# A change to a kernel

A Trainium2 kernel in raw Bass for eight cores. Each change is traced through the code before it is run; then its result is given, and at the end why.

## The inputs

From the reference program:

~~~python
kernel_name = 'mk_hybrid_d1_jaxref_1024_317c5b'
~~~

The reference program's inputs, by name, type and shape, before any split over the cores:

~~~text
L0_attn_a_x: float32 [8, 2048, 1024]
L0_attn_a_q_proj_weight: float32 [1024, 1024]
L0_attn_a_k_proj_weight: float32 [1024, 1024]
L0_attn_a_v_proj_weight: float32 [1024, 1024]
L0_attn_a_o_proj_weight: float32 [1024, 1024]
L0_attn_b_Wq: float32 [1024, 1024]
L0_attn_b_Wv: float32 [1024, 1024]
L0_attn_b_Wg: float32 [1024, 1024]
L0_attn_b_Wo: float32 [1024, 1024]
L0_attn_b_beta: float32 [16]
L0_attn_b_ln_gamma: float32 [1024]
L0_attn_b_ln_beta: float32 [1024]
L0_ffn_gw1: float32 [256, 1024]
L0_ffn_gb1: float32 [256]
L0_ffn_gw2: float32 [8, 256]
L0_ffn_gb2: float32 [8]
L0_ffn_qWm: float32 [1024, 1024]
L0_ffn_qU: float32 [8, 1024, 16]
L0_ffn_qS: float32 [8, 16]
L0_ffn_qV: float32 [8, 16, 1024]
L0_ffn_qb: float32 [1024]
L0_ffn_kWm: float32 [1024, 1024]
L0_ffn_kU: float32 [8, 1024, 16]
L0_ffn_kS: float32 [8, 16]
L0_ffn_kV: float32 [8, 16, 1024]
L0_ffn_kb: float32 [1024]
L0_ffn_vWm: float32 [1024, 1024]
L0_ffn_vU: float32 [8, 1024, 16]
L0_ffn_vS: float32 [8, 16]
L0_ffn_vV: float32 [8, 16, 1024]
L0_ffn_vb: float32 [1024]
L0_ffn_oWm: float32 [1024, 1024]
L0_ffn_oU: float32 [8, 1024, 16]
L0_ffn_oS: float32 [8, 16]
L0_ffn_oV: float32 [8, 16, 1024]
L0_ffn_ob: float32 [1024]
~~~

## The kernel

This version passes the check below. Parts that the changes do not touch are left out, as marked.

~~~python
import numpy as np
import ml_dtypes
import concourse.bass as bass
import concourse.mybir as mybir
from concourse.bass_utils import run_bass_kernel_spmd
F32 = mybir.dt.float32
BF16 = mybir.dt.bfloat16
AF = mybir.ActivationFunctionType
ALU = mybir.AluOpType
AX = mybir.AxisListType
D = 1024
T = 2048
ND = 8
NT = 16
NP = 8
DH = 64
CH = 512
EPS = 1e-5
ASCALE = float(DH) ** -0.5
NRING = 6
FFN = ("f1", "f2")
class Grp:
    def __init__(self, kind, L, args, n, w, by="v", gap=0):
        self.kind, self.L, self.args = kind, L, args
        self.n, self.w, self.by, self.gap = n, w, by, gap
        self.f = self.rel = self.bank = None
        self.before = None
class Cyc:
    def __init__(self, g, tk, last):
        self.g, self.tk, self.last = g, tk, last
        self.tiles = []
        self.pv = self.dn = None
class Att:
    def __init__(self, L, h, p, n):
        self.L, self.h, self.p = L, h, p
        self.n = n
        self.gi = None
class Plan:
    def __init__(self):
        self.steps = []
        self.at = {}
        self.nf = self.nv = self.na = 0
        self.nt = self.ncy = self.nd = self.ng = 0
        self.tick = 0
        self.later = []
        self.banks = [7]
        self.turn = 0
        self.bank_user = {}
        self.cnt = {}
        self.raws = {}
        self.norms = []
    def step(self, *a):
        self.steps.append(a)
    def count(self, name, key=None, n=1):
        self.cnt[name] = self.cnt.get(name, 0) + n
        if key is not None:
            self.at[key] = self.cnt[name]
        return self.cnt[name]
    def delay(self, d, key, *a):
        self.later.append((self.tick + d, key, a))
    def flush(self, upto=None, key=None):
        keep = []
        for due, k, a in self.later:
            if (upto is not None and due <= upto) or (key is not None and k == key):
                self.special(a)
            else:
                keep.append((due, k, a))
        self.later = keep
# ... lines 69 to 81 left out
    def advance(self):
        self.tick += 1
        self.flush(upto=self.tick)
    def begin(self, grp):
        bank = self.banks[self.turn % len(self.banks)]
        self.turn += 1
        grp.bank = bank
        grp.before = self.bank_user.get(bank)
        self.bank_user[bank] = grp
        self.nf += 1
        grp.f = self.nf
        self.at[("f", grp.kind, grp.L) + grp.args] = grp.f
    def atoms(self, grp, i0, i1):
        if i0 == 0:
            if grp.kind == "T":
                self.flush(key=("ln", grp.L, grp.args[0]))
            self.begin(grp)
        self.step("F", grp, i0, i1)
        if i1 == grp.n:
            if grp.by == "v":
                self.nv += 1
                grp.rel = self.nv
                self.at[("v", grp.kind, grp.L) + grp.args] = grp.rel
            else:
                self.na += 1
                grp.rel = self.na
                self.at[("a", grp.kind, grp.L) + grp.args] = grp.rel
            self.step("fe", grp)
            self.after(grp)
    def after(self, grp):
        L, k, a = grp.L, grp.kind, grp.args
# ... lines 113 to 134 left out
        elif k in ("EK", "EQ", "EO") and a[-1] == 1:
            self.raw_next(L, grp.rel)
    def raw_next(self, L, rel):
        if self.raws[L]:
            self.step("rl", L, self.raws[L].pop(0), rel)
    def xl(self, L, t):
        if L in FFN:
            self.count("ob", ("ob", L, t))
        self.step("xl", L, t)
    def norm(self, L, t):
        self.count("ln1", ("ln1", L, t))
        self.step("ln1", L, t)
        self.delay(1, ("ln", L, t), "rs", L, t)
        self.delay(2, ("ln", L, t), "ln2", L, t)
    def dense(self, items):
        for it in items:
            if isinstance(it, Grp):
                self.atoms(it, 0, it.n)
                self.advance()
            else:
                self.do(it)
    def do(self, st):
        self.step(*st)
    def snap(self):
        return (self.nf, self.nv, self.na)
def build_plan():
    P = Plan()
    def o_items(L, tiles, by="v"):
        out = []
        for i, t in enumerate(tiles):
            if t == 0:
                out += [("xl", L, x) for x in range(3)]
            out.append(Grp("O", L, (t, 0), ND, 1.0))
            if L != "f2" and i > 1:
                out.append(Grp("T", L, (tiles[i - 2],), ND, 0.35, by))
            out.append(Grp("O", L, (t, 1), ND, 1.0))
        if L != "f2":
            out += [Grp("T", L, (x,), ND, 0.35, by) for x in tiles[-2:]]
        return out
    def kq_items(L, h, p, k_ch, extra=()):
        out = []
        ek, eq = [], []
        if L in FFN:
            if k_ch and p + 1 < NP:
                ek = [Grp("EK", L, (p + 1, i), 4, 0.35) for i in range(2)]
            nh, np_ = (h, p + 1) if p + 1 < NP else (h + 1, 0)
            if nh < 2:
                eq = [Grp("EQ", L, (nh, np_, i), 4, 0.35) for i in range(2)]
        elif (h, p) != (1, NP - 1):
            nx = (h, p + 1) if p + 1 < NP else (1, 0)
            out += [("wl", L, "K") + nx, ("wl", L, "Q") + nx]
        ks = [Grp("K", L, (p, ch), ND, 1.0) for ch in k_ch]
        qs = [Grp("Q", L, (h, p, cl), ND, 1.0) for cl in range(2)]
        nk = [Grp("NK", L, (p, ch // 2), 2, 1.0, gap=2) for ch in k_ch[::2]]
        nq = Grp("NQ", L, (h, p), 2, 1.0, gap=2)
        for g in nk + [nq]:
            P.at[("nid", g.kind, L) + g.args] = len(P.norms)
            P.norms.append(g)
        if len(ks) == 4:
            out += ks[:3] + [nk[0], ks[3]] + ek + [qs[0], nk[1], qs[1]] + eq + [nq]
        elif len(ks) == 2:
            out += ks + [qs[0], nk[0], qs[1], nq]
        else:
            out += qs + eq + list(extra) + [nq]
        return out
    def do(st):
        if st[0] == "xl":
            P.xl(st[1], st[2])
        elif st[0] == "wl":
            P.count("wl" + st[2], st)
            P.step("wl", st)
        else:
            P.step(*st)
    P.do = do
    def attention(L, h, jobs):
        P.banks, P.turn = [7], 0
        P.step("att_on", P.nv, P.na)
        if h == 1:
            P.at[("base", L)] = P.nf
        causal = L == "a"
        cyc = []
        for p in range(NP):
# ... lines 217 to 221 left out
            for tk in range(n):
                c = Cyc(g, tk, tk == n - 1)
                for cl in range(2):
                    j = tk - 8 * h - 4 * cl
                    s = 128 * j if causal and j > 0 else 0
                    if s < CH:
                        P.nt += 1
                        c.tiles.append((cl, s, causal and j >= 0, P.nt))
                P.ncy += 1
                c.pv = P.ncy
                P.at[("cyc", P.nt)] = c
                for (_, _, _, ti) in c.tiles:
                    P.at[("tile", ti)] = c
                cyc.append(c)
        per = len(cyc) // NP
        queue = []
        for items, by in jobs:
            for it in items:
                queue.append((it, min(by * per - 2, len(cyc) - 1), (by - 1) * per))
        wleft = [sum(it.w * it.n for it, b, _ in queue if isinstance(it, Grp) and b <= k)
                 for k in range(len(cyc))]
        done_w = 0.0
        credit = 0.0
        qi, ai, done_k = 0, 0, -9
        def fill(k, must):
            nonlocal qi, ai, done_w, credit, done_k
            while qi < len(queue):
                it, by, early = queue[qi]
                if not isinstance(it, Grp):
                    P.do(it)
                    qi += 1
                    continue
                if credit <= 0 and not must:
                    return
                if it.kind == "Q" and k < early:
                    return
                if ai == 0 and k < done_k + it.gap and not must:
                    return
                a1 = it.n if must else min(it.n, ai + max(1, int(credit / it.w + 0.999)))
                P.atoms(it, ai, a1)
                credit -= (a1 - ai) * it.w
                done_w += (a1 - ai) * it.w
                ai = a1
                if ai == it.n:
                    qi, ai, done_k = qi + 1, 0, k
                    return
        pend = []
        def close(c):
            P.step("PV", c)
            pend.append(c)
            if len(pend) == 2 or c.last:
                P.nd += 1
                for x in pend:
                    x.dn = P.nd
                P.step("D", list(pend))
                pend.clear()
            if c.last:
                P.flush(key="gn")
                P.step("ge", c.g, c)
                P.count("cx", ("cx", L, h, c.g.p))
                for i in range(10):
                    P.delay(1 + i * min(c.g.n - 2, 10) // 10, "gn", "gn", c.g, i)
        for k, c in enumerate(cyc):
            P.step("S", c)
            P.step("E", c)
            if any(m for _, _, m, _ in c.tiles):
                for (_, _, m, ti) in c.tiles:
                    if m:
                        P.count("mk", ("mk", ti))
                P.step("mk", c)
            rate = 0.0
            for k2 in range(k, len(cyc)):
                need = wleft[k2] - done_w
                if need > 0:
                    rate = max(rate, need / (k2 - k + 1))
            credit = min(credit, 0.0) + rate
            back = credit / 2 if rate > 5.0 else 0.0
            credit -= back
            fill(k, False)
            if k > 0:
                close(cyc[k - 1])
            credit += back
            if back:
                fill(k, False)
            while qi < len(queue) and queue[qi][1] <= k:
                fill(k, True)
            P.advance()
        close(cyc[-1])
        P.flush(key="gn")
        while qi < len(queue):
            fill(len(cyc), True)
    P.banks, P.turn = [7, 0, 1, 2, 3], 0
    do(("wl", "a", "K", 0, 0))
# ... lines 315 to 318 left out
    def do_x(st):
        if st[0] == "norm":
            P.norm("x", st[1])
        else:
            do(st)
    P.do = do_x
    kq = {(g.kind,) + g.args: g for g in kq_items("a", 0, 0, (0, 1)) if isinstance(g, Grp)}
    items = [("norm", 0), ("norm", 1)]
# ... lines 327 to 336 left out
    P.flush(upto=P.tick + 5)
    jobs = []
# ... lines 339 to 348 left out
    P.flush(upto=P.tick + 5)
    jobs = []
# ... lines 351 to 355 left out
    P.flush(upto=P.tick + 5)
    def tail(L):
        P.banks, P.turn = [7, 0, 1, 2, 3], 0
        P.step("att_off", P.nt, P.nv)
        P.dense(o_items(L, list(range(8, NT)), "a"))
        P.flush(upto=P.tick + 5)
    def ffn(L):
# ... lines 363 to 368 left out
        P.raws[L] = seq
# ... lines 370 to 382 left out
        items = []
# ... lines 384 to 391 left out
        P.flush(upto=P.tick + 5)
        jobs = []
        for p in range(1, NP):
            jobs.append((kq_items(L, 0, p, (0, 1, 2, 3)), p))
        jobs.append((kq_items(L, 1, 0, ()), NP))
        attention(L, 0, jobs)
        P.flush(upto=P.tick + 5)
        jobs = []
        P.count("ol", ("ol", L))
        P.step("o_load", L)
        eo = []
        for blk in range(ND):
            eo.append([Grp("EO", L, (blk, j), 1, 1.0) for j in range(2)])
        for p in range(1, NP):
            jobs.append((kq_items(L, 1, p, (), eo[2 * p - 2] + eo[2 * p - 1] if p <= 4 else ()), p))
        jobs.append((o_items(L, list(range(8))), NP))
        attention(L, 1, jobs)
        P.flush(upto=P.tick + 5)
    def b_layer():
        P.step("b_load", P.ncy, P.nd)
        tail("f1")
        P.step("b_begin")
        P.banks, P.turn = [7, 0, 1, 2, 3, 4, 5, 6], 0
        for c in range(4):
            items = []
            for d in range(ND):
                items += [Grp("bv", "b", (c, d), ND, 1.0), Grp("bq", "b", (c, d), ND, 1.0)]
                items += [("ysq", c, d)]
            P.dense(items)
            P.dense([Grp("bs", "b", (c, 0), ND, 1.0), Grp("bs", "b", (c, 1), ND, 1.0)])
            P.step("bst", c)
            P.dense([Grp("bg", "b", (c, d), ND, 1.0, "a") for d in range(ND)])
            if c == 1:
                P.step("o_load", "b")
            if c >= 1:
                its = o_items("b", list(range(4 * c - 4, 4 * c)))
                q = 0
                for it in its:
                    if isinstance(it, Grp) and it.kind == "O":
                        P.count("ba", ("ba", c, q))
                        P.step("bap", c, q)
                        q += 1
                    P.dense([it])
            else:
                for d in range(ND):
                    P.count("ba", ("ba", c, d))
                    P.step("bap", c, d)
    def b_tail():
        P.dense(o_items("b", list(range(12, NT)), "a"))
        P.flush(upto=P.tick + 5)
    ffn("f1")
    b_layer()
    ffn("f2")
    tail("f2")
    return P
def _mk_consts():
    identb = np.eye(128, dtype=np.float32).astype(ml_dtypes.bfloat16)
    ones = np.ones((128, 128), dtype=ml_dtypes.bfloat16)
    p = np.arange(128)[:, None]
    f = np.arange(128)[None, :]
    tri = (f >= p).astype(np.float32)
    tri2 = np.concatenate([tri, tri], axis=1).astype(ml_dtypes.bfloat16)
    selp = np.zeros((128, 8), dtype=np.float32)
    for q in range(128):
        selp[q, q // 16] = 1.0
    return dict(IDENTB=identb, ONES=ones, TRI=tri2, SELP=selp)
ARENA = {"x": ("XB", None), "a": ("XA", "XB"), "f1": ("XB", "XA"),
         "b": ("XA", "XB"), "f2": ("XB", "XA")}
NEXT = {"x": "a", "a": "f1", "f1": "b", "b": "f2"}
SRC = {"x": "xin", "a": "xin", "f1": "Xs", "b": "Xs", "f2": "Xs"}
DST = {"a": "Xs", "f1": "Xs", "b": "Xs", "f2": "y"}
class Eng:
    def __init__(self, eng):
        self.e = eng
        self.seen = {}
    def wait_ge(self, sem, v):
        if v and v > self.seen.get(sem.name, 0):
            self.seen[sem.name] = v
            self.e.wait_ge(sem, v)
def build_program():
    nc = bass.Bass("TRN2", target_bir_lowering=False)
    P = build_plan()
    at = P.at
    dr = {}
    def din(name, shape, dtype=F32):
        dr[name] = nc.dram_tensor(name, shape, dtype, kind="ExternalInput")
# ... lines 478 to 501 left out
    dr["y"] = nc.dram_tensor("y", [T, D], F32, kind="ExternalOutput")
    dr["Xs"] = nc.dram_tensor("Xs", [T, D], F32, kind="Internal")
    def sb(name, shape, dt):
        return nc.alloc_sbuf_tensor(name, shape, dt)
    XA = sb("XA", [128, 16384], BF16)
    XB = sb("XB", [128, 16384], BF16)
    KT = sb("KT", [128, 16384], BF16)
    VT = sb("VT", [128, 16384], BF16)
    W1 = sb("W1", [128, 8192], BF16)
    ARE = {"XA": XA, "XB": XB}
    IDENTB = sb("IDENTBs", [128, 128], BF16)
    ONES = sb("ONESs", [128, 128], BF16)
    TRI = sb("TRIs", [128, 256], BF16)
    SELP = sb("SELPs", [128, 8], F32)
    CST = sb("CST", [128, 64], F32)
    FBQ, FBK = CST[:, 0:8], CST[:, 8:16]
    GB1, GB2 = CST[:, 16:18], CST[:, 18:26]
    FS = CST[:, 26:30]
    BETA, GAM, BET = CST[:, 30:38], CST[:, 38:46], CST[:, 46:54]
    EPSC = CST[:, 54:55]
    GW2 = sb("GW2s", [128, 16], F32)
    LAM = sb("LAM", [128, 8], F32)
    CAR = sb("CAR", [128, 8], F32)
    SM = sb("SM", [128, 96], F32)
    PWR = sb("PWR", [128, 2], F32)
    NEGC = sb("NEGC", [128, 16], F32)
    KMX = sb("KMX", [128, 32], F32)
    ONESF = sb("ONESF", [128, 1], F32)
    STT = [sb(f"STT{i}", [128, 12], F32) for i in range(2)]
    MV = [sb(f"MV{i}", [128, 2], F32) for i in range(2)]
    RSD = [sb(f"RSD{i}", [128, 2], F32) for i in range(2)]
    MISC = sb("MISC", [128, 29 * 1024], BF16)
    mo = [0]
    def misc(n):
        a = MISC[:, mo[0]:mo[0] + n]
        mo[0] += n
        return a
    RING = [misc(1024) for _ in range(NRING)]
    QT = [misc(1024) for _ in range(2)]
    KS = misc(1024)
    QS = misc(1024)
    RAWB = [misc(2048) for _ in range(2)]
    RAW = [a.bitcast(F32) for a in RAWB]
    LVT = {x: misc(1024) for x in "kqv"}
    LU = {x: misc(1024) for x in "kqv"}
    LVT["o"], LU["o"] = LVT["v"], LU["v"]
    SQ = misc(2048)
    DN = misc(1024).bitcast(F32)
    PVF = [misc(1024).bitcast(F32) for _ in range(2)]
    RB = [misc(1024).bitcast(F32) for _ in range(2)]
    OB = misc(2048).bitcast(F32)
# ... lines 553 to 555 left out
    VB = MISC[:, 4096:6144].bitcast(F32)
    ACC = {"a": MISC[:, 17408:19456].bitcast(F32), "b": MISC[:, 20480:22528].bitcast(F32)}
    YB = [[MISC[:, i * 4096 + d * 512:i * 4096 + (d + 1) * 512] for d in range(ND)]
          for i in range(2)]
    YQ = [MISC[:, 8192 + d * 512:8192 + (d + 1) * 512] for d in range(ND)]
    ST = [MISC[:, 12288 + i * 1024:12288 + (i + 1) * 1024].bitcast(F32) for i in range(2)]
    BM = [MISC[:, 14336 + i * 1024:14336 + (i + 1) * 1024].bitcast(F32) for i in range(4)]
    Z1 = [MISC[:, 18432 + i * 1024:18432 + (i + 1) * 1024].bitcast(F32) for i in range(2)] + PVF
    GT = [[VT[:, 8192 + i * 4096 + d * 512:8192 + i * 4096 + (d + 1) * 512]
           for d in range(ND)] for i in range(2)]
    BW = {"bv": KT[:, 0:8192], "bq": KT[:, 8192:16384], "bg": VT[:, 0:8192]}
    PSD = [nc.alloc_psum_tensor(f"psd{i}", [128, 1024], F32) for i in range(2)]
    PSX = [nc.alloc_psum_tensor(f"psx{i}", [128, 512], F32) for i in range(4)]
    BK = [PSD[0][:, 0:512], PSD[0][:, 512:1024], PSD[1][:, 0:512], PSD[1][:, 512:1024],
          PSX[0][:], PSX[1][:], PSX[2][:], PSX[3][:]]
    PVB = [BK[4], BK[5]]
    DENB = BK[6]
    def xcol(name, dt, t0, n):
        o = (t0 // 1024) * 8192 + dt * 1024 + t0 % 1024
        return ARE[name][:, o:o + n]
    def xt(L, dt, t0, n):
        return xcol(ARENA[L][0], dt, t0, n)
    def ctx(L, dt, t0, n):
        return xcol(ARENA[L][1], dt, t0, n)
    def xo(L, t):
        base = (8192 if L == "x" else 0) + (t % 3) * 2048
        return ARE[ARENA[L][0]][:, base:base + 2048].bitcast(F32)
    def xn(L, t):
        base = (8192 if L == "x" else 0) + 6144 + (t % 2) * 1024
        return ARE[ARENA[L][0]][:, base:base + 1024]
    sem = nc.alloc_semaphore
    sSC, sPV, sDN, sFL = sem("t_score"), sem("t_pv"), sem("t_den"), sem("t_grp")
    aEX, aGE, aYQ, aGT, aBS = (sem("s_exp"), sem("s_grp"),
                                         sem("s_ysq"), sem("s_gate"), sem("s_bst"))
    vFE, vGE, vCX, vLN, vXN, vPR, vGT, vBS, vBA, vSF = (
        sem("v_grp"), sem("v_pvout"), sem("v_ctx"), sem("v_stat"), sem("v_xn"), sem("v_pool"),
        sem("v_gate"), sem("v_bst"), sem("v_bap"), sem("v_self"))
    gMK, gSQ, gOB = sem("g_mask"), sem("g_sq"), sem("g_ob")
    dXL = [sem(f"d_xl{i}") for i in range(3)]
    dXS = [sem(f"d_xs{i}") for i in range(3)]
    dRW = [sem(f"d_raw{i}") for i in range(6)]
    dWL = {"V": sem("d_wv"), "O": sem("d_wo"), "K": [sem("d_wk0"), sem("d_wk1")],
           "Q": [sem("d_wq0"), sem("d_wq1")]}
    dCO, dLR, dOL, dGL = sem("d_const"), sem("d_lr"), sem("d_ol"), sem("d_gl")
    dID = sem("d_ident")
    dBW = [sem(f"d_bw{d}") for d in range(ND)]
    sGA = sem("t_gate")
    gPR, gZ, aZ = sem("g_pool"), sem("g_z"), sem("s_z")
    gNG, gRS, gSF = sem("g_guard"), sem("g_rstd"), sem("g_self")
    aLM = sem("s_lam")
    aSF = sem("s_self")
    consts = [(ONES[:], "ONES"), (TRI[:], "TRI"), (SELP[:], "SELP"),
              (FBQ, "fbq"), (FBK, "fbk"), (GB1, "gb1"), (GB2, "gb2"), (FS, "fS"),
              (BETA, "bbeta"), (GAM, "bgam"), (BET, "bbet"), (GW2[:], "gw2"), (OB, "fbo")]
    NCO = 16 * len(consts)
    dv = {}
    n = {"xl": [0] * 3, "xs": [0] * 3}
    for st in P.steps:
        if st[0] == "xl":
            s_ = st[2] % 3
            n["xl"][s_] += 16
            dv[("xl", st[1], st[2])] = n["xl"][s_]
        elif st[0] == "xs":
            s_ = st[2] % 3
            n["xs"][s_] += 16
            dv[("xs", st[1], st[2])] = n["xs"][s_]
    xs_end = n["xs"]
    rawslot, rawval = {}, {}
    cntr = [0] * 6
# ... lines 625 to 627 left out
    for st in P.steps:
# ... lines 629 to 639 left out
    def rawplace(L, s_):
        if s_ < 2:
            return RAW[s_]
        o = 8192 + (s_ - 2) * 2048
        return ARE[ARENA[L][1]][:, o:o + 2048].bitcast(F32)
    def raw(key):
        return rawplace(key[0], rawslot[key])
    NGV, NGA = 16, 3
    def gate_v(L, n_):
        return (at[("gate", L)] - 1) * NGV + n_
    with nc.Block("main") as blk:
        @blk.tensor
        def _(t_):
# ... lines 653 to 655 left out
            def operands(g):
# ... lines 657 to 678 left out
                elif k in ("K", "Q"):
# ... lines 680 to 683 left out
                    else:
                        h = (a[1] // 2) if k == "K" else a[0]
                        p = a[0] if k == "K" else a[1]
                        n_ = at[("wl", L, k, h, p)]
                        t.wait_ge(dWL[k][(n_ - 1) % 2], 16 * ((n_ - 1) // 2 + 1))
                elif k == "NK":
                    t.wait_ge(gSQ, at[("sqk", L, a[0], 2 * a[1] + 1)])
# ... lines 691 to 698 left out
                elif k == "O":
                    if L == "b":
                        c = a[0] // 4
                        t.wait_ge(vBA, at[("ba", c, 7)])
                        t.wait_ge(dWL["O"], 32)
                    else:
# ... lines 705 to 712 left out
                elif k == "bs":
                    if a[1] == 0:
                        t.wait_ge(vFE, at[("v", "bq", "b", a[0], 7)])
                    else:
                        t.wait_ge(aYQ, 8 * a[0] + 8)
# ... lines 718 to 763 left out
            for st in P.steps:
                if st[0] == "F":
# ... lines 766 to 768 left out
                    for i in range(st[2], st[3]):
                        if g.kind in ("bv", "bq", "bg") and g.args[0] == 0 and i == 0:
                            t.wait_ge(dBW[g.args[1]], 48)
                        ins = atom(g, i)
                    if st[3] == g.n:
                        ins.then_inc(sFL, 1)
                elif st[0] == "att_on":
                    t.wait_ge(vFE, st[1])
# ... lines 777 to 829 left out
                elif st[0] == "gate":
                    L = st[1]
# ... lines 832 to 836 left out
                    t.wait_ge(vSF, 2)
                    t.wait_ge(gPR, at[("pr", src, NT - 1)])
                    for dt in range(ND):
                        ins = mm(BK[4][:, 16 + dt:17 + dt], ACC[src][:, dt * 128:(dt + 1) * 128], ONESF[:],
# ... lines 841 to 855 left out
        def _(s_):
# ... lines 857 to 863 left out
            for st in P.steps:
# ... lines 865 to 880 left out
                elif st[0] == "fe" and st[1].by == "a":
                    g = st[1]
                    L, a = g.L, g.args
                    s.wait_ge(sFL, g.f)
                    if g.kind == "T":
                        nx = NEXT[L]
                        src = BK[g.bank].bitcast(BF16).rearrange("p (a n) -> p a n", a=ND)
                        o = (a[0] // 8) * 8192 + (a[0] % 8) * 128
                        dst = ARE[ARENA[nx][0]][:, (a[0] // 8) * 8192:(a[0] // 8 + 1) * 8192].rearrange(
                            "p (a n) -> p a n", a=ND)[:, :, (a[0] % 8) * 128:(a[0] % 8 + 1) * 128]
                        s_.copy(dst, src).then_inc(aGE, 1)
                    elif g.kind == "bg":
                        c, d = a
                        if c >= 2:
                            s.wait_ge(vBA, at[("ba", c - 2, d)])
                        s_.activation(GT[c % 2][d], BK[g.bank], AF.Silu).then_inc(aGE, 1)
                elif st[0] == "b_begin":
                    s_.activation(LAM[:], BETA, AF.Sigmoid).then_inc(aLM, 1)
                elif st[0] == "ysq":
                    _, c, d = st
                    s.wait_ge(vFE, at[("v", "bq", "b", c, d)])
                    if c >= 1:
                        s.wait_ge(sFL, at[("f", "bs", "b", c - 1, 1)])
                    s_.activation(YQ[d], YB[c % 2][d], AF.Square).then_inc(aYQ, 1)
                elif st[0] == "bap":
                    _, c, d = st
                    s.wait_ge(gZ, at[("ba", c, d)])
                    s_.activation(Z1[d % 4], Z1[d % 4], AF.Identity, bias=BET[:, d:d + 1],
                                  scale=GAM[:, d:d + 1]).then_inc(aZ, 1)
                elif st[0] == "bst":
                    c = st[1]
                    s.wait_ge(vBS, 2 * c + 1)
                    s_.activation(BM[1], BM[1], AF.Ln, bias=EPSC).then_inc(aSF, 1)
                    nself[0] += 1
                    s.wait_ge(aSF, nself[0])
                    s_.activation(BM[2], BM[1], AF.Exp, scale=-0.5).then_inc(aBS, 1)
                elif st[0] == "gate":
                    L = st[1]
# ... lines 919 to 926 left out
        def _(v_):
# ... lines 928 to 931 left out
            gn_at = {}
            def chain(ins):
                nself[0] += 1
                ins.then_inc(vSF, 1)
            def join():
                v.wait_ge(vSF, nself[0])
            chain(v_.memset(EPSC, EPS))
            chain(v_.memset(ONESF[:], 1.0))
            for st in P.steps:
                if st[0] == "att_on":
                    v.wait_ge(dCO, NCO)
                if st[0] == "fe" and st[1].by == "v":
                    g = st[1]
                    L, a, k, o = g.L, g.args, g.kind, BK[g.bank]
                    v.wait_ge(sFL, g.f)
                    if k == "V":
                        m, j = a
# ... lines 949 to 995 left out
                    elif k == "O":
                        tt, j = a
                        if L in FFN:
                            v.wait_ge(gOB, at[("ob", L, tt)])
                        v.wait_ge(dXL[tt % 3], dv[("xl", L, tt)])
                        x = xo(L, tt)[:, j * 512:(j + 1) * 512]
                        ins = v_.tensor_add(x, o, x)
# ... lines 1003 to 1018 left out
                    elif k == "bq":
                        c, d = a
                        v.wait_ge(vFE, at[("v", "bv", "b", c, d)])
                        if c >= 2:
                            v.wait_ge(sFL, at[("f", "bs", "b", c - 2, 0)])
                        chain(v_.tensor_copy(CAR[:, d:d + 1], ST[d % 2][:, CH - 1:CH]))
                        car_at[d] = nself[0]
# ... lines 1026 to 1039 left out
                elif st[0] == "gn":
# ... lines 1041 to 1054 left out
                    else:
                        cl = i - 8
                        v.wait_ge(vSF, gn_at[5 + 2 * cl])
                        if g.L in FFN and g.h == 0 and g.p == 0:
                            for tt in (13, 14, 15):
                                v.wait_ge(dXS[tt % 3], dv[("xs", "a" if g.L == "f1" else "b", tt)])
                        ins = v_.tensor_mul(ctx(g.L, g.p, g.h * 1024 + cl * CH, CH), PVF[cl], RB[cl])
                        if cl == 1:
                            ins.then_inc(vCX, 1)
                elif st[0] == "ln1":
                    _, L, tt = st
                    if L == "x":
                        v.wait_ge(dXL[tt % 3], dv[("xl", L, tt)])
                    else:
                        v.wait_ge(vFE, at[("v", "O", L, tt, 1)])
                    x = xo(L, tt)
                    for j in range(2):
                        ins = v_.bn_stats(STT[tt % 2][:, 6 * j:6 * j + 6], x[:, j * 512:(j + 1) * 512])
                    chain(ins)
                    join()
                    v_.bn_aggr(MV[tt % 2][:], STT[tt % 2][:]).then_inc(vLN, 1)
                elif st[0] == "ln2":
                    _, L, tt = st
                    v.wait_ge(vLN, at[("ln1", L, tt)])
                    v.wait_ge(gRS, at[("rs", L, tt)])
                    if ("f", "T", L, tt - 2) in at:
                        v.wait_ge(sFL, at[("f", "T", L, tt - 2)])
                    if ("pr", L, tt - 2) in at:
                        v.wait_ge(gPR, at[("pr", L, tt - 2)])
                    v_.tensor_scalar(xn(L, tt), xo(L, tt), MV[tt % 2][:, 0:1], RSD[tt % 2][:, 0:1],
                                     ALU.subtract, ALU.mult).then_inc(vXN, 1)
                elif st[0] == "bst":
                    c = st[1]
                    v.wait_ge(vFE, at[("v", "bs", "b", c, 1)])
                    chain(v_.tensor_mul(BM[3], BM[0], BM[0]))
                    join()
                    v_.tensor_sub(BM[1], BM[1], BM[3]).then_inc(vBS, 1)
                    v.wait_ge(aBS, c + 1)
                    v_.tensor_mul(BM[3], BM[0], BM[2]).then_inc(vBS, 1)
                elif st[0] == "bap":
                    _, c, d = st
                    if c == 0 and d == 0:
                        for tt in (13, 14, 15):
                            v.wait_ge(dXS[tt % 3], dv[("xs", "f1", tt)])
                    v.wait_ge(aGE, at[("a", "bg", "b", c, d)])
                    v.wait_ge(aZ, at[("ba", c, d)])
                    v_.tensor_mul(ctx("b", d, c * CH, CH), Z1[d % 4], GT[c % 2][d]).then_inc(vBA, 1)
                elif st[0] == "gate":
                    L = st[1]
                    base = gates[0] * NGV
                    nv_ = [base]
                    def gi_(ins):
                        nv_[0] += 1
                        ins.then_inc(vGT, 1)
                    def gj():
                        v.wait_ge(vGT, nv_[0])
# ... lines 1111 to 1116 left out
                    gj()
                    gi_(v_.tensor_scalar(SM[:, 31:32], SM[:, 24:25], -1.0, None, ALU.mult))
                    gi_(v_.tensor_scalar(SM[:, 40:48], SM[:, 16:24], SM[:, 25:26], None, ALU.is_ge))
                    gj()
                    v.wait_ge(aGT, gates[0] * NGA + 3)
# ... lines 1122 to 1138 left out
                elif st[0] == "o_load" and st[1] in FFN:
                    L = st[1]
                    key = (L, "Uo")
                    v.wait_ge(dRW[rawslot[key]], rawval[key])
                    v.wait_ge(sFL, at[("f", "EV", L, 7, 1)])
                    v_.tensor_scalar(LU["o"], raw(key), SM[:, 63:64], None, ALU.mult).then_inc(vGT, 1)
        @blk.gpsimd
        def _(g_):
# ... lines 1147 to 1151 left out
            for st in P.steps:
                if st[0] == "rs":
                    _, L, tt = st
                    g.wait_ge(vLN, at[("ln1", L, tt)])
                    n_self += 1
                    g_.tensor_scalar(RSD[tt % 2][:, 0:1], MV[tt % 2][:, 1:2], EPS, None,
                                     ALU.add).then_inc(gSF, 1)
                    g.wait_ge(gSF, n_self)
                    g_.tensor_tensor(RSD[tt % 2][:, 0:1], RSD[tt % 2][:, 0:1], PWR[:, 0:1],
                                     ALU.pow).then_inc(gRS, 1)
                elif st[0] == "pr":
                    _, L, tt = st
                    g.wait_ge(vXN, at[("ln2", L, tt)])
                    if tt == 0:
                        ins = g_.tensor_copy(ACC[L], xn(L, tt))
                    else:
                        g.wait_ge(gPR, at[("pr", L, tt)] - 1)
                        ins = g_.tensor_add(ACC[L], ACC[L], xn(L, tt))
                    ins.then_inc(gPR, 1)
                elif st[0] == "bap":
                    _, c, d = st
                    n_ = at[("ba", c, d)]
                    g.wait_ge(vBS, 2 * c + 2)
                    if n_ > 4:
                        g.wait_ge(vBA, n_ - 4)
                    z = Z1[d % 4]
                    n_self += 1
                    g_.tensor_mul(z, YB[c % 2][d], BM[2]).then_inc(gSF, 1)
                    g.wait_ge(gSF, n_self)
                    g_.tensor_sub(z, z, BM[3]).then_inc(gZ, 1)
                elif st[0] == "neg":
                    _, L, h, q, grp = st
# ... lines 1184 to 1193 left out
                    g_.tensor_scalar(NEGC[:, col:col + 1], NEGC[:, col:col + 1],
                                     -ASCALE if L == "a" else -1.0, None, ALU.mult).then_inc(gNG, 1)
                if st[0] == "wl":
                    _, L, x, h, p = st[1]
# ... lines 1198 to 1201 left out
                    elif x == "O":
                        g.wait_ge(sFL, at[("f", "V", "a", NT - 1, 1)])
                        g_.dma_start(W1[:].rearrange("q (i j) -> q i j", i=ND),
                                     dr["aWo"][:].rearrange("(i q) j -> q i j", q=128)
                                     ).then_inc(dWL["O"], 16)
                    else:
                        n_ = at[st[1]]
                        if n_ > 2:
                            h2, p2 = divmod(n_ - 3, NP)
                            if x == "K":
                                g.wait_ge(sFL, at[("f", "K", "a", p2, 2 * h2 + 1)])
                            else:
                                g.wait_ge(sFL, at[("f", "Q", "a", h2, p2, 1)])
                        dst = (KS2 if x == "K" else QS2)[(n_ - 1) % 2]
                        g_.dma_start(dst, dr["aWk" if x == "K" else "aWq"][p]
                                     ).then_inc(dWL[x][(n_ - 1) % 2], 16)
                elif st[0] == "sq":
                    _, L, x = st[:3]
                    if x == "K":
                        p, ch = st[3:]
                        nid, i = at[("nid", "NK", L, p, ch // 2)], ch % 2
                        src = KT[:, p * 2048 + ch * CH:p * 2048 + (ch + 1) * CH]
                        g.wait_ge(vFE, at[("v", "K", L, p, ch)])
                    else:
                        h, p, cl = st[3:]
# ... lines 1227 to 1229 left out
                    if nid >= 2:
                        g.wait_ge(sFL, P.norms[nid - 2].f)
                    o = (nid % 2) * 1024 + i * CH
                    g_.tensor_mul(SQ[:, o:o + CH], src, src).then_inc(gSQ, 1)
# ... lines 1234 to 1241 left out
                elif st[0] == "xl" and st[1] in FFN:
                    _, L, tt = st
                    g.wait_ge(dCO, NCO)
                    g.wait_ge(dXL[tt % 3], dv[("xl", L, tt)])
                    g_.tensor_add(xo(L, tt), xo(L, tt), OB).then_inc(gOB, 1)
                elif st[0] == "f_load":
                    L = st[1]
                    if L == "f2":
                        g.wait_ge(vBA, at[("ba", 3, 7)])
                    for x in "vkq":
                        g_.dma_start(LVT[x], dr[f"fVT{x}"][:]).then_inc(dLR, 16)
                elif st[0] == "o_load" and st[1] in FFN:
                    L = st[1]
                    g.wait_ge(sFL, at[("f", "EV", L, ND - 1, 1)])
                    g_.dma_start(LVT["o"], dr["fVTo"][:]).then_inc(dOL, 16)
                elif st[0] == "o_load":
                    g.wait_ge(sFL, at[("f", "O", "f1", NT - 1, 1)])
                    g_.dma_start(W1[:].rearrange("q (i j) -> q i j", i=ND),
                                 dr["bWo"][:].rearrange("(i q) j -> q i j", q=128)
                                 ).then_inc(dWL["O"], 16)
                elif st[0] == "b_load":
                    g.wait_ge(sPV, st[1])
                    g.wait_ge(sDN, st[2])
                    for d in range(ND):
                        for x in ("bv", "bq", "bg"):
                            g_.dma_start(BW[x][:, d * 1024:(d + 1) * 1024],
                                         dr["bW" + x[1]][d]).then_inc(dBW[d], 16)
        @blk.sync
        def _(p_):
            p = Eng(p_)
            for st in P.steps:
                if st[0] == "xl":
                    _, L, tt = st
                    if L == "x":
                        if tt >= 3:
                            p.wait_ge(vXN, at[("ln2", L, tt - 3)])
                    else:
                        p.wait_ge(sFL, at[("f", "bg", "b", 1, 7)] if L == "b" else at[("base", L)])
                        if tt >= 3:
                            p.wait_ge(dXS[tt % 3], dv[("xs", L, tt - 3)])
                            if L != "f2":
                                p.wait_ge(vXN, at[("ln2", L, tt - 3)])
                        if L != "a":
                            before = {"f1": "a", "b": "f1", "f2": "b"}[L]
                            p.wait_ge(dXS[tt % 3], dv[("xs", before, tt)])
                    p_.dma_start(xo(L, tt), dr[SRC[L]][tt * 128:(tt + 1) * 128, :]
                                 ).then_inc(dXL[tt % 3], 16)
                elif st[0] == "xs":
                    _, L, tt = st
                    p.wait_ge(vFE, at[("v", "O", L, tt, 1)])
                    p_.dma_start(dr[DST[L]][tt * 128:(tt + 1) * 128, :], xo(L, tt)
                                 ).then_inc(dXS[tt % 3], 16)
                elif st[0] == "f_load":
                    L = st[1]
                    p.wait_ge(sPV, st[2])
                    p.wait_ge(sDN, st[3])
                    p.wait_ge(sFL, at[("f", "Q", "a", 1, NP - 1, 1)])
                    if L == "f2":
                        p.wait_ge(vBA, at[("ba", 3, 7)])
                    p_.dma_start(GW1, dr["gw1"][:]).then_inc(dGL, 16)
                    p_.dma_start(VB, dr["fbv"][:]).then_inc(dGL, 16)
# ... lines 1303 to 1317 left out
            for i in range(3):
                p.wait_ge(dXS[i], xs_end[i])
    return nc
def host_inputs(inp):
    c = np.ascontiguousarray
    def a(name):
        return np.asarray(inp[name], dtype=np.float32)
    def slices(w):
        return c(w.reshape(8, 128, 8, 128).transpose(0, 3, 2, 1).reshape(8, 128, 1024))
# ... lines 1327 to 1344 left out
    d["fbv"] = c(np.tile(a("L0_ffn_vb").reshape(1, D), (128, 1)))
    d["fbo"] = c(np.tile(a("L0_ffn_ob").reshape(1, D), (128, 1)))
# ... lines 1347 to 1349 left out
    d["gb2"] = c(np.tile(a("L0_ffn_gb2").reshape(1, 8), (128, 1)))
# ... lines 1351 to 1354 left out
def kernel(**inp):
    shared = host_inputs(inp)
    x = np.asarray(inp["L0_attn_a_x"])
    nc = build_program()
    in_maps = []
    for b in range(8):
        m = dict(shared)
        m["xin"] = np.ascontiguousarray(x[b])
        in_maps.append(m)
    res = run_bass_kernel_spmd(nc, in_maps, core_ids=list(range(8)))
    out = np.stack([np.asarray(r["y"]) for r in res.results], axis=0)
    return np.ascontiguousarray(out.astype(np.float32))
~~~

## The check

Each version is built for the chip and then run in the instruction-level simulator with its race detector on. The run must end, and the outputs must be finite and agree with the reference within bounds. A version can fail by a data race, a semaphore race, a deadlock, NaN or inf, wrong values, a read of memory that it has not written, or a refusal by the build. The simulator fills memory that was never written with NaN and refuses most reads of bytes that still belong to an earlier tile. The race detector takes semaphore waits and drains, with what follows from them, as order. Queue order serves between TensorE's matmuls and transposes, except in the row-tile case below; on another engine it does not order a compute instruction's write after an earlier compute instruction's read, whatever the distance. It also counts as data races, when nothing orders them, two engines on one PSUM bank and 32-partition quadrant, reads included; two matmuls from different row tiles of one tiling mode into one bank and quadrant; and two Pool instructions in which different Q7 cores both read or both write the same 16 partitions, the cores being counted from each operand's start partition. A wait on an engine's compute instruction covers its earlier compute instructions. Most reads of SBUF or PSUM bytes last written under another tensor's name are refused, padding included.

## Change 1, to the kernel above

~~~diff
--- before.py
+++ after.py
@@ -20,9 +20,10 @@
 NRING = 6
 FFN = ("f1", "f2")
 class Grp:
-    def __init__(self, kind, L, args, n, w, by="v", gap=0):
+    def __init__(self, kind, L, args, n, w, by="v", source=None):
         self.kind, self.L, self.args = kind, L, args
-        self.n, self.w, self.by, self.gap = n, w, by, gap
+        self.n, self.w, self.by, self.source = n, w, by, source
+        self.done_k = None
         self.f = self.rel = self.bank = None
         self.before = None
 class Cyc:
@@ -185,8 +186,8 @@
             out += [("wl", L, "K") + nx, ("wl", L, "Q") + nx]
         ks = [Grp("K", L, (p, ch), ND, 1.0) for ch in k_ch]
         qs = [Grp("Q", L, (h, p, cl), ND, 1.0) for cl in range(2)]
-        nk = [Grp("NK", L, (p, ch // 2), 2, 1.0, gap=2) for ch in k_ch[::2]]
-        nq = Grp("NQ", L, (h, p), 2, 1.0, gap=2)
+        nk = [Grp("NK", L, (p, ch // 2), 2, 1.0, source=ks[2 * i + 1]) for i, ch in enumerate(k_ch[::2])]
+        nq = Grp("NQ", L, (h, p), 2, 1.0, source=qs[1])
         for g in nk + [nq]:
             P.at[("nid", g.kind, L) + g.args] = len(P.norms)
             P.norms.append(g)
@@ -237,14 +238,18 @@
         queue = []
         for items, by in jobs:
             for it in items:
+                if isinstance(it, Grp) and it.source is not None:
+                    it.source.done_k = None
+        for items, by in jobs:
+            for it in items:
                 queue.append((it, min(by * per - 2, len(cyc) - 1), (by - 1) * per))
         wleft = [sum(it.w * it.n for it, b, _ in queue if isinstance(it, Grp) and b <= k)
                  for k in range(len(cyc))]
         done_w = 0.0
         credit = 0.0
-        qi, ai, done_k = 0, 0, -9
+        qi, ai = 0, 0
         def fill(k, must):
-            nonlocal qi, ai, done_w, credit, done_k
+            nonlocal qi, ai, done_w, credit
             while qi < len(queue):
                 it, by, early = queue[qi]
                 if not isinstance(it, Grp):
@@ -255,7 +260,8 @@
                     return
                 if it.kind == "Q" and k < early:
                     return
-                if ai == 0 and k < done_k + it.gap and not must:
+                if it.source is not None and it.source.done_k is not None \
+                        and k < it.source.done_k + 2 and not must:
                     return
                 a1 = it.n if must else min(it.n, ai + max(1, int(credit / it.w + 0.999)))
                 P.atoms(it, ai, a1)
@@ -263,7 +269,8 @@
                 done_w += (a1 - ai) * it.w
                 ai = a1
                 if ai == it.n:
-                    qi, ai, done_k = qi + 1, 0, k
+                    it.done_k = k
+                    qi, ai = qi + 1, 0
                     return
         pend = []
         def close(c):
@@ -294,7 +301,9 @@
                 need = wleft[k2] - done_w
                 if need > 0:
                     rate = max(rate, need / (k2 - k + 1))
-            credit = min(credit, 0.0) + rate
+            credit = min(credit, 1.0) + rate
+            if rate <= 5.0:
+                credit += -1.2 if len(pend) == 1 else 1.2
             back = credit / 2 if rate > 5.0 else 0.0
             credit -= back
             fill(k, False)
@@ -412,30 +421,34 @@
         tail("f1")
         P.step("b_begin")
         P.banks, P.turn = [7, 0, 1, 2, 3, 4, 5, 6], 0
+        def bap(c, d):
+            P.count("ba", ("ba", c, d))
+            P.step("bap", c, d)
         for c in range(4):
-            items = []
+            o = {}
+            if c >= 1:
+                its = o_items("b", list(range(4 * c - 4, 4 * c)))
+                n_o = [i for i, g in enumerate(its) if isinstance(g, Grp) and g.kind == "O" and g.args[1] == 0]
+                o = {3: its[:n_o[1]], 4: its[n_o[1]:n_o[2]], 6: its[n_o[2]:n_o[3]], 7: its[n_o[3]:]}
             for d in range(ND):
-                items += [Grp("bv", "b", (c, d), ND, 1.0), Grp("bq", "b", (c, d), ND, 1.0)]
-                items += [("ysq", c, d)]
-            P.dense(items)
+                P.dense([Grp("bv", "b", (c, d), ND, 1.0), Grp("bq", "b", (c, d), ND, 1.0), ("ysq", c, d)])
+                if c >= 1 and d < 2:
+                    bap(c - 1, 6 + d)
+                P.dense(o.get(d, []))
+            if c == 0:
+                P.step("o_load", "b")
             P.dense([Grp("bs", "b", (c, 0), ND, 1.0), Grp("bs", "b", (c, 1), ND, 1.0)])
             P.step("bst", c)
-            P.dense([Grp("bg", "b", (c, d), ND, 1.0, "a") for d in range(ND)])
-            if c == 1:
-                P.step("o_load", "b")
-            if c >= 1:
-                its = o_items("b", list(range(4 * c - 4, 4 * c)))
-                q = 0
-                for it in its:
-                    if isinstance(it, Grp) and it.kind == "O":
-                        P.count("ba", ("ba", c, q))
-                        P.step("bap", c, q)
-                        q += 1
-                    P.dense([it])
-            else:
-                for d in range(ND):
-                    P.count("ba", ("ba", c, d))
-                    P.step("bap", c, d)
+            for d in range(ND):
+                P.count("bz", ("bz", c, d))
+                if d % 2:
+                    P.count("bzg", ("bzg", c, d))
+                P.step("bz", c, d)
+                P.dense([Grp("bg", "b", (c, d), ND, 1.0, "a")])
+                if d >= 2:
+                    bap(c, d - 2)
+        bap(3, 6)
+        bap(3, 7)
     def b_tail():
         P.dense(o_items("b", list(range(12, NT)), "a"))
         P.flush(upto=P.tick + 5)
@@ -600,7 +613,7 @@
     dID = sem("d_ident")
     dBW = [sem(f"d_bw{d}") for d in range(ND)]
     sGA = sem("t_gate")
-    gPR, gZ, aZ = sem("g_pool"), sem("g_z"), sem("s_z")
+    gPR, gZ, aZ, vZ = sem("g_pool"), sem("g_z"), sem("s_z"), sem("v_z")
     gNG, gRS, gSF = sem("g_guard"), sem("g_rstd"), sem("g_self")
     aLM = sem("s_lam")
     aSF = sem("s_self")
@@ -902,9 +915,12 @@
                     if c >= 1:
                         s.wait_ge(sFL, at[("f", "bs", "b", c - 1, 1)])
                     s_.activation(YQ[d], YB[c % 2][d], AF.Square).then_inc(aYQ, 1)
-                elif st[0] == "bap":
+                elif st[0] == "bz":
                     _, c, d = st
-                    s.wait_ge(gZ, at[("ba", c, d)])
+                    if d % 2:
+                        s.wait_ge(gZ, at[("bzg", c, d)])
+                    else:
+                        s.wait_ge(vZ, at[("bz", c, d)] - at[("bzg", c, d + 1)] + 1)
                     s_.activation(Z1[d % 4], Z1[d % 4], AF.Identity, bias=BET[:, d:d + 1],
                                   scale=GAM[:, d:d + 1]).then_inc(aZ, 1)
                 elif st[0] == "bst":
@@ -1083,6 +1099,16 @@
                         v.wait_ge(gPR, at[("pr", L, tt - 2)])
                     v_.tensor_scalar(xn(L, tt), xo(L, tt), MV[tt % 2][:, 0:1], RSD[tt % 2][:, 0:1],
                                      ALU.subtract, ALU.mult).then_inc(vXN, 1)
+                elif st[0] == "bz" and st[2] % 2 == 0:
+                    _, c, d = st
+                    n_ = at[("bz", c, d)]
+                    if n_ > 4:
+                        v.wait_ge(vBA, n_ - 4)
+                    z = Z1[d % 4]
+                    v.wait_ge(vBS, 2 * c + 2)
+                    chain(v_.tensor_mul(z, YB[c % 2][d], BM[2]))
+                    join()
+                    v_.tensor_sub(z, z, BM[3]).then_inc(vZ, 1)
                 elif st[0] == "bst":
                     c = st[1]
                     v.wait_ge(vFE, at[("v", "bs", "b", c, 1)])
@@ -1168,9 +1194,9 @@
                         g.wait_ge(gPR, at[("pr", L, tt)] - 1)
                         ins = g_.tensor_add(ACC[L], ACC[L], xn(L, tt))
                     ins.then_inc(gPR, 1)
-                elif st[0] == "bap":
+                elif st[0] == "bz" and st[2] % 2:
                     _, c, d = st
-                    n_ = at[("ba", c, d)]
+                    n_ = at[("bz", c, d)]
                     g.wait_ge(vBS, 2 * c + 2)
                     if n_ > 4:
                         g.wait_ge(vBA, n_ - 4)
~~~

### Trace

1. The diff in order.
- Grp: `gap` becomes `source`, and `done_k` is added.
- kq_items: NK and NQ name a source K or Q group.
- attention: `done_k` is cleared per queue. `fill` tests `it.source.done_k + 2`. Credit is capped at 1.0 and shifted by ±1.2.
- b_layer: O groups of chunk c-1 move among the bv/bq groups of chunk c, at d = 3, 4, 6, 7. `o_load` moves to c = 0. New `bz` steps sit among the bg groups, and `bap` trails by two.
- Semaphore `vZ` is added. ScalarE's affine moves to `bz`, with even d waiting on vZ and odd d on gZ.
- VectorE gains the even-d normalisation of Z1[0] and Z1[2]. GpSimd keeps odd d.

2. kq_items indices. For k_ch = (0,1,2,3), i = 0,1 selects ks[1] and ks[3]. For (0,1) it selects ks[1], and for () there is no NK. `qs[1]` always exists. All printed uses stay in range, and no printed reader of `gap` is left.

3. Attention pacing. Does a cleared `done_k` starve a group? A None source skips the test, and the loop `while qi < len(queue) and queue[qi][1] <= k: fill(k, True)` forces overdue items, with `must` bypassing the credit and source tests. Negative credit only delays. In `fill`, `a1` is at least `ai + 1`, and a changed plan is re-indexed through `at`. The build of the queue finishes. The body of `operands` is partly left out, so its data waits for these groups are not traced further.

4. New semaphore arithmetic. Per chunk `bz` counts 8 and `bzg` counts 4. ScalarE's even wait is `at[bz] - at[bzg(d+1)] + 1`. At c=0, d=0 it is 1-1+1 = 1; at d=2 it is 3-2+1 = 2; at c=1, d=0 it is 9-5+1 = 5; at c=3, d=6 it is 31-16+1 = 16. These equal the ordinal of the even normalisation. Odd waits on gZ are 1, 2, … 16. Each of vZ and gZ has one incrementing engine, so no different increment can meet the wait.

5. Z1 reuse. `Z1[d % 4]` is used again four bz steps later. VectorE and GpSimd both wait `v/g.wait_ge(vBA, n_ - 4)`. At c=0, d=4, n_=5 asks vBA >= 1, which is bap(0,0). In plan order bap(0,0) comes at d=2, before bz(0,4), so VectorE is not waiting for its own later work. At c=1, d=0, n_=9 asks vBA >= 5, and bap(0,6) and bap(0,7) have already been issued at d=0 and 1 of c=1. This closes. The multiply and subtract on VectorE are separated by `join()`, which matters because the Trainium skill's VectorE page says that the engine's pipeline drain does not make a same-engine read-after-write safe.

6. BM reuse. Is BM[3], overwritten by VectorE at bst(c+1), still being read by GpSimd at bz(c,7)? VectorE's bap(c,7) executes before that, under `v.wait_ge(aZ, at[("ba", c, d)])`, and the aZ increment follows gZ. The bap and bz ordinals both run 1 to 32 in d order, so that wait still means the right affine. BM[2], which ScalarE rewrites, is covered by ScalarE's own gZ and vZ waits.

7. W1 load. `o_load` for b is now at c=0. GpSimd waits for O f1 (15,1), which tail("f1") placed earlier, then writes W1. PE's O groups wait `dWL["O"], 32`. No cycle arises there.

8. Moved O groups at c = 1. `its = o_items("b", [0..3])` is three xl steps, O(0,0), O(0,1), O(1,0), O(1,1), O(2,0), T0, O(2,1), O(3,0), T1, O(3,1), T2, T3. The O(.,0) positions are n_o = 3, 5, 7, 10. Thus o[3] = its[:5] holds xl 0 to 2, O(0,0) and O(0,1), emitted after bq(1,3).

9. Group numbers, with F the count at b_begin. Chunk 0 uses 16 + 2 + 8 = 26. In chunk 1, d=0 to 3 give F+27 to F+34; O(0,0) is F+35, O(0,1) F+36; d=4 gives F+37 and 38; O(1,0) and O(1,1) are F+39 and 40; d=5 gives 41 and 42; d=6 gives 43 and 44; three more reach 47; bv(1,7) and bq(1,7) are F+48 and F+49; five more reach 54; bs are F+55 and 56; bg(1,0) to bg(1,7) are F+57 to F+64.

10. What brings the residual tile in? The sync engine has, for xl, `p.wait_ge(sFL, at[("f", "bg", "b", 1, 7)] if L == "b" else at[("base", L)])`. This line is unchanged. So the loads of b tiles 0 to 2 wait for sFL >= F+64. The reason is visible: `xo("b", t)` lies in XA columns 0 to 6143, inside the half that holds the input of tokens 0 to 1023, read by chunks 0 and 1 including bg(1,7). Previously the O groups came after bg(1,7) in the plan; now they come before.

11. Who needs the loads earlier? VectorE's `fe` of O(0,0) runs `v.wait_ge(dXL[tt % 3], dv[("xl", L, tt)])` with tt = 0, then adds into x. Could dXL[0] already hold that value from another layer? `dv` is cumulative over all xl steps of slot 0, so this value needs the b load itself. VectorE stops there.

12. Can PE still reach bg(1,7)? The printed operand wait for bs at a[1] == 0 is `t.wait_ge(vFE, at[("v", "bq", "b", a[0], 7)])`. The fe of bq(1,7) follows the fe of O(0,0) in the same VectorE program, so vFE cannot reach that value while VectorE is stopped. bs(1,0) at F+55 precedes bg(1,7) at F+64 on PE. The body that waits on `grp.before` is left out, but the bs wait alone stops PE.

13. Does Eng's cache skip the sync wait? It skips only if `seen` is already >= v. Earlier sync waits on sFL in the printed plan concern earlier groups (base, Q), with smaller numbers. The wait is emitted. The cycle is therefore sync (sFL F+64) → PE (vFE of bq(1,7)) → VectorE (dXL[0]) → sync.

14. Other places, briefly. YB[0] overwritten at c=2: VectorE has already passed all bap(0,*), which follow every bz(0,*). GT reuse keeps `s.wait_ge(vBA, at[("ba", c - 2, d)])`. The new VectorE operands are SBUF fp32 or bf16, which is legal.

15. Weighing. Everything before chunk 1 of layer b shows no fault in printed lines. The three-engine cycle does not depend on timing: each wait is unconditional and each increment lies behind another of the waits. The forecast is a hang in chunk 1 of layer b, with VectorE waiting for the residual load of tile 0.

Verdict before the run: it deadlocks (chance of passing: 3 in 100).

### Result

The version deadlocked.

~~~text
DeadlockException: Deadlock detected!
simulate(): machine quiescent with 5 timeline(s) still parked — deadlock:
  Core 0: PE waits for DVE, DVE waits for SP, SP waits for PE.
  Core 0: PE is stuck at I-9812 (EventSemaphore, just before kernel.py:771): v_grp (Sem109) is 450 and must be >= 451. DVE I-22423 (TensorTensor, kernel.py:1018) would add 1, but comes 1 instruction after I-22422, where DVE is stuck; 329 more instructions would add to it.
  Core 0: DVE is stuck at I-22422 (EventSemaphore, just before kernel.py:1018): d_xl0 (Sem122) is 288 and must be >= 304. SP I-25789 (DMACopy, kernel.py:1313) would add 16, but comes 1 instruction after I-25788, where SP is stuck; 11 more instructions would add to it.
  Core 0: SP is stuck at I-25788 (EventSemaphore, just before kernel.py:1313): t_grp (Sem103) is 490 and must be >= 512. PE I-9820 (Matmult, kernel.py:771) would add 1, but comes 8 instructions after I-9812, where PE is stuck; 349 more instructions would add to it.
  Core 0: PL is stuck at I-25067 (EventSemaphore, just before kernel.py:1183): v_stat (Sem112) is 48 and must be >= 49. DVE I-22430 (BNStatsAggregate, kernel.py:1091) would add 1, but comes 8 instructions after I-22422, where DVE is stuck; 15 more instructions would add to it.
  Core 0: ACT is stuck at I-18526 (EventSemaphore, just before kernel.py:917): v_grp (Sem109) is 450 and must be >= 454. DVE I-22423 (TensorTensor, kernel.py:1018) would add 1, but comes 1 instruction after I-22422, where DVE is stuck; 329 more instructions would add to it.
~~~

## Trying a fix

Steps 10 to 13 found it. DVE needs d_xl0 304, SP needs t_grp 512, `bg(1,7)`, and PE stops at 490, F+42. PE's v_grp 451 comes from O(0,0), likely for its bank before bv(1,6), ahead of step 12's bs wait.

~~~diff
--- before.py
+++ after.py
@@ -591,10 +591,15 @@
     def ctx(L, dt, t0, n):
         return xcol(ARENA[L][1], dt, t0, n)
+    def rows(L, t):
+        early = L == "b" and t < 4
+        return ARE[ARENA[L][1 if early else 0]], 8192 if L == "x" or early else 0
     def xo(L, t):
-        base = (8192 if L == "x" else 0) + (t % 3) * 2048
-        return ARE[ARENA[L][0]][:, base:base + 2048].bitcast(F32)
+        ar, base = rows(L, t)
+        base += (t % 3) * 2048
+        return ar[:, base:base + 2048].bitcast(F32)
     def xn(L, t):
-        base = (8192 if L == "x" else 0) + 6144 + (t % 2) * 1024
-        return ARE[ARENA[L][0]][:, base:base + 1024]
+        ar, base = rows(L, t)
+        base += 6144 + (t % 2) * 1024
+        return ar[:, base:base + 1024]
     sem = nc.alloc_semaphore
     sSC, sPV, sDN, sFL = sem("t_score"), sem("t_pv"), sem("t_den"), sem("t_grp")
@@ -1123,4 +1128,9 @@
                         for tt in (13, 14, 15):
                             v.wait_ge(dXS[tt % 3], dv[("xs", "f1", tt)])
+                    if c == 2 and d == 0:
+                        for tt in (1, 2, 3):
+                            v.wait_ge(dXS[tt % 3], dv[("xs", "b", tt)])
+                        v.wait_ge(sFL, at[("f", "T", "b", 3)])
+                        v.wait_ge(gPR, at[("pr", "b", 3)])
                     v.wait_ge(aGE, at[("a", "bg", "b", c, d)])
                     v.wait_ge(aZ, at[("ba", c, d)])
@@ -1303,5 +1313,9 @@
                             p.wait_ge(vXN, at[("ln2", L, tt - 3)])
                     else:
-                        p.wait_ge(sFL, at[("f", "bg", "b", 1, 7)] if L == "b" else at[("base", L)])
+                        if L == "b":
+                            p.wait_ge(sFL, at[("f", "bg", "b", 1, 7)] if tt >= 4
+                                      else at[("f", "O", "f1", NT - 1, 1)])
+                        else:
+                            p.wait_ge(sFL, at[("base", L)])
                         if tt >= 3:
                             p.wait_ge(dXS[tt % 3], dv[("xs", L, tt - 3)])
~~~

Tiles 0 to 3 of b move to the second half of XB, unused between the last f1 reads and bap(2,0), so their loads need no bg(1,7). Tile 4 keeps that wait, after the load of tile 3. New waits hold bap(2,0) for the stores, transposes and pooling of those tiles. The risk lies in left-out lines that place xn themselves, in the plan order of later loads, and in f2, which has not run yet. Chance of passing: 77 in 100.

The patched version passed the check.

The run confirms that the three-way wait is gone and that layer b and f2 finish with right values; the patched version was not run on a chip. The patch cures the fault and leaves the moved groups in place. Loads of tiles 4 to 15 keep the old wait. The printed `begin` gives O(0,0), F+35, and bv(1,6), F+43, the same bank, since they are eight turns apart over eight banks; only the wait on `grp.before` itself stands in left-out lines. No run tested the `bap` waits alone.

## Why change 1 failed

A wait on a fixed group number is safe only while nothing that leads to that group depends on the waiting load or on anything queued behind it. The rule comes from the code and the message. Before the change the O groups stood after all of chunk 1's `bg` groups in the plan, so the load's wait was met before any add needed the tile.

These are real semaphore waits, so a chip would hang too (not run); the Trainium skill on debugging hangs lists unsatisfiable waits as a cause.

The trace in hindsight. The forecast was right, and steps 9 to 11 decided it. The recounts hold: 512 for bg(1,7) is step 9's F+64, so F is 448, and PE's 490 is F+42, which is bq(1,5).

Step 13 is false in one edge: "PE (vFE of bq(1,7))". PE stopped earlier, after F+42, needing v_grp 451, the release of O(0,0). Step 12's bs wait would also have closed a cycle, but PE never reached it. Step 12 named `grp.before` as left out, and the result suggests it bound first.

The result settles the doubt over sync's cached wait: SP is parked at that wait. It does not test the Z1, BM or GT closures past this point; those lines stand in the patched version, which passed.

To carry over. When groups move earlier in a plan, find every wait keyed to a fixed later group on the queues that feed them, and check that the awaited group can still finish without the moved group's release. Count bank reuse too, since it may stop the PE sooner than data waits.
